# A change to a kernel

A Trainium2 kernel in raw Bass. Each change is traced through the code before it is run; then its result is given, and at the end why.

## The inputs

From the reference program:

~~~python
kernel_name = 'mk_hybrid_d1_jaxref_r8_7be352'
~~~

The reference program's inputs, by name, type and shape:

~~~text
L0_attn_a_x: float32 [2, 512, 256]
L0_attn_a_qkv: float32 [256, 768]
L0_attn_a_o_proj: float32 [256, 256]
L0_attn_a_gamma: float32 [256]
L0_attn_a_beta: float32 [256]
L0_attn_b_D_param: float32 [256]
L0_attn_b_log_dt: float32 [256]
L0_attn_b_A_real_log: float32 [256, 8]
L0_attn_b_A_imag: float32 [256, 8]
L0_attn_b_C_re: float32 [256, 8]
L0_attn_b_C_im: float32 [256, 8]
L0_ffn_gate_w: float32 [256, 768]
L0_ffn_up_w: float32 [256, 768]
L0_ffn_down_w: float32 [768, 256]
L0_ffn_gate_scale: float32 [768]
L0_ffn_up_scale: float32 [768]
L0_ffn_down_scale: float32 [256]
~~~

## The kernel

This version passes the check below. Parts that the changes do not touch are left out, as marked.

~~~python
from contextlib import ExitStack
import numpy as np
import concourse.bass as bass
from concourse import mybir
F32 = mybir.dt.float32
F16 = mybir.dt.float16
BF16 = mybir.dt.bfloat16
U32 = mybir.dt.uint32
I32 = mybir.dt.int32
ALU = mybir.AluOpType
ACT = mybir.ActivationFunctionType
AX_X = mybir.AxisListType.X
# ... lines 13 to 24 left out
def hybrid_layer(nc, x, qkv, o_proj, gamma, beta, d_param, log_dt, a_real_log, a_imag, c_re, c_im,
                 gate_w, up_w, down_w, gate_scale, up_scale, down_scale, out):
    B, S, H = x.shape
    KEY = qkv.shape[1] // 3
    I = gate_w.shape[1]
    N = a_imag.shape[1]
    T = S // P
    C = H // P
    M = I // P
    K = B * T
    HN = C * N
    assert KEY == H and C == 2 and T == 4 and B == 2 and H * 2 == 512
    ctx = ExitStack()
    with ctx:
        def sb(name, shape, dt=F32):
            return ctx.enter_context(nc.sbuf_tensor(name, shape, dt))
        def sem(name):
            return ctx.enter_context(nc.semaphore(name))
# ... lines 43 to 46 left out
        x3 = x_plus
        x4 = x_in
        normed = sb("normed", [P, K, H])
# ... lines 50 to 56 left out
        xn_cols = sb("xn_cols", [P, B, C, S])
        g_cols = sb("g_cols", [P, B, C, S])
        v_rows = sb("v_rows", [P, B, T, H])
# ... lines 60 to 74 left out
        beyond = sb("beyond", [P, 4])
        down_scale_all = sb("down_scale_all", [P, H])
# ... lines 77 to 90 left out
        mean_var = sb("mean_var", [P, 4, K, 2])
        var_eps = sb("var_eps", [P, 5, K])
        rstd = sb("rstd", [P, 5, K])
        one_rstd = sb("one_rstd", [P, K])
        std = sb("std", [P, K])
        mean_rstd = sb("mean_rstd", [P, 4, K])
        neg_mean_rstd = sb("neg_mean_rstd", [P, 4, K])
# ... lines 98 to 100 left out
        h_head = sb("h_head", [P, C, S], F16)
        h_tail = sb("h_tail", [P, C, S], F16)
        silu_table = sb("silu_table", [P, 1])
        gated = sb("gated", [P, 2, S])
        FUSED = 4
        fused = sb("fused", [P, FUSED, S])
        f_head = sb("f_head", [P, M, S], F16)
        f_tail = sb("f_tail", [P, M, S], F16)
        s4d_in = sb("s4d_in", [P, 4, HN])
        e_in = sb("e_in", [P, HN + C])
        s4d = sb("s4d", [P, 40, HN + C])
        two_k = sb("two_k", [P, HN + C], I32)
        taps = sb("taps", [P, 2, C])
        taps_all = sb("taps_all", [P, 2, H])
        x_lag = sb("x_lag", [P, T, H])
        psum = ctx.enter_context(nc.psum_tensor("psum", [P, 8, 512], F32))
        x_loaded = [sem(f"x_loaded{n}") for n in range(K // 2)]
        q_loaded, k_loaded, v_loaded, wo_loaded = sem("q_loaded"), sem("k_loaded"), sem("v_loaded"), sem("wo_loaded")
        params_loaded, scales_loaded = sem("params_loaded"), sem("scales_loaded")
        a_loaded, c_loaded = sem("a_loaded"), sem("c_loaded")
        angle_ready, omega_loaded = sem("angle_ready"), sem("omega_loaded")
        w_loaded = [sem("gate_loaded"), sem("up_loaded"), sem("down_loaded")]
        down_scale_loaded = sem("down_scale_loaded")
        taps_spread, taps_loaded, out_stored = sem("taps_spread"), sem("taps_loaded"), sem("out_stored")
        pool_step = sem("pool_step")
        ident_ready, consts_ready = sem("ident_ready"), sem("consts_ready")
        params_turned, params_ready = sem("params_turned"), sem("params_ready")
        scales_turned, scales_ready = sem("scales_turned"), sem("scales_ready")
        dve_step = sem("dve_step")
# ... lines 130 to 136 stand in the diff
        wqk_made, wvo_made, wqk_ready, wvo_ready = sem("wqk_made"), sem("wvo_made"), sem("wqk_ready"), sem("wvo_ready")
        g_made, g_by_act, g_by_dve = sem("g_made"), sem("g_by_act"), sem("g_by_dve")
        v_made, v_by_act, v_by_dve = sem("v_made"), sem("v_by_act"), sem("v_by_dve")
        x_plus_ready = sem("x_plus_ready")
        scores_made, max_ready, probs_ready = sem("scores_made"), sem("max_ready"), sem("probs_ready")
        probs_turned, probs_cols_ready = sem("probs_turned"), sem("probs_cols_ready")
        attn_made, x1_ready = sem("attn_made"), sem("x1_ready")
        squares_ready, norms_made, norms_read = sem("squares_ready"), sem("norms_made"), sem("norms_read")
        x_plus_scales_ready = sem("x_plus_scales_ready")
        beyond_ready, beyond_summed, beyond_read = sem("beyond_ready"), sem("beyond_summed"), sem("beyond_read")
        fit_ready, bound_squared, bound_ready = sem("fit_ready"), sem("bound_squared"), sem("bound_ready")
        grid_ready, gate_up_ready, down_ready = sem("grid_ready"), sem("gate_up_ready"), sem("down_ready")
        down_rounded = sem("down_rounded")
        h_ready = [sem("h_first_ready"), sem("h_second_ready")]
        h_turned, h_head_ready, h_tail_ready = sem("h_turned"), sem("h_head_ready"), sem("h_tail_ready")
        gate_made, up_made, gated_ready = sem("gate_made"), sem("up_made"), sem("gated_ready")
        fused_ready, f_head_ready = sem("fused_ready"), sem("f_head_ready")
        f_tail_by_pool, f_tail_by_dve = sem("f_tail_by_pool"), sem("f_tail_by_dve")
# ... lines 155 to 162 stand in the diff
        BANK_V = [[2, 3], [4, 5]]
        BANK_S, BANK_PT, BANK_O = [6, 7], [2, 3], [0, 1]
        raws = (gate_raw, up_raw, down_raw)
        I_ALL = slice(0, C * I)
        def flat(tensor):
            return tensor[:].rearrange("p c n -> p (c n)")
        lifted = (flat(x2)[:, I_ALL], flat(scaled_down)[:, I_ALL], flat(down_raw))
        BANK_H, BANK_GATE, BANK_UP, BANK_DOWN = [4, 5], [6, 2], [7, 3], [0, 1]
        x_tiles = x.rearrange("b (t p) h -> p (b t) h", p=P)
        out_tiles = out.rearrange("b (t p) h -> p (b t) h", p=P)
        tile_of = [(b, t) for b in range(B) for t in range(T)]
        BANK_LAST = BANK_DOWN + BANK_H
        def down_columns(n, t):
            if n == 2 * B - 1:
                return psum[:, BANK_LAST[t], 0:H]
            return psum[:, BANK_DOWN[t // 2], H * (t % 2):H * (t % 2) + H]
        HALVES = (slice(0, S // 2), slice(S // 2, S))
        def parts_of(n, m):
            return enumerate(HALVES) if n == 2 * B - 1 and m == M - 1 else [(0, slice(0, S))]
        block = ctx.enter_context(nc.Block())
        @block.sync
        def _(sp):
            def load_x(n):
                sp.dma_start(x_in[:, 2 * n:2 * n + 2, :], x_tiles[:, 2 * n:2 * n + 2, :]).then_inc(x_loaded[n], 16)
            def load_chunks(to, array, loaded):
                sp.dma_start(to, array.rearrange("(c p) n -> p c n", p=P)).then_inc(loaded, 16)
            def load_rows(to, vectors, loaded):
                at = 0
                for vector in vectors:
# ... lines 192 to 207 left out
            sp.dma_start(down_scale_all[:], down_scale.partition_broadcast(P)).then_inc(down_scale_loaded, 16)
            def store(tiles):
                sp.dma_start(out_tiles[:, tiles, :], x4[:, tiles, :]).then_inc(out_stored, 16)
# ... lines 211 to 215 left out
            store(slice(T, T + 2))
            sp.wait_ge(x4_by_pool, T + 2)
            store(slice(T + 2, T + 3))
            sp.wait_ge(out_stored, 16 * (K // 2 + 1))
        @block.gpsimd
        def _(pool):
            count = [0]
            def step(ins):
                count[0] += 1
                ins.then_inc(pool_step, 1)
                pool.wait_ge(pool_step, count[0])
            step(pool.memset(ident[:], 0.0))
            pool.affine_select(out=ident[:], in_=ident[:], compare_op=ALU.not_equal, fill=1.0, base=0,
                               pattern=[[-1, P]], channel_multiplier=1).then_inc(ident_ready, 1)
            step(pool.memset(neg_half[:], -0.5))
            def load_s4d(n, array, loaded):
                pool.dma_start(s4d_in[:, n, :].rearrange("p (c n) -> p c n", c=C),
                               array.rearrange("(c p) n -> p c n", p=P)).then_inc(loaded, 16)
            def inverse_std(n, k, count=1, twice=False, negative_mean=False, with_std=False):
                pool.wait_ge(stats_ready[n], k + count)
                factor, eps = (1.0 + EPS, EPS * EPS) if twice else (1.0, EPS)
                mark(pool.tensor_scalar(var_eps[:, n, k:k + count], mean_var[:, n, k:k + count, 1], factor, eps, ALU.mult, ALU.add))
                if negative_mean:
                    mark(pool.tensor_scalar(mean_rstd[:, n, k:k + count], mean_var[:, n, k:k + count, 0], -1.0, 1.0,
                                            ALU.mult, ALU.mult))
                settle()
                power = pool.tensor_tensor(rstd[:, n, k:k + count], var_eps[:, n, k:k + count], neg_half[:, 0:count], ALU.pow)
                power.then_inc(rstd_ready[n], count)
# ... lines 244 to 254 stand in the diff
            def settle():
                pool.wait_ge(pool_step, count[0])
            at = lambda n: s4d[:, n, 0:HN]
            omega, cr, ci, decay = s4d_in[:, 1, :], s4d_in[:, 2, :], s4d_in[:, 3, :], at(7)
            def product(n, left, right, op=ALU.mult):
                mark(pool.tensor_tensor(at(n), left, right, op))
            def taps_begin():
                pool.wait_ge(c_loaded, 32)
                pool.wait_ge(magnitude_ready, 1)
                pool.wait_ge(trig_out, 1)
                product(17, at(14), at(16))
                product(19, at(12), at(12))
                settle()
                mark(pool.tensor_scalar(at(18), at(17), 1.0, 1.0, ALU.add, ALU.mult))
                mark(pool.tensor_scalar(at(19), at(19), -2.0, 1.0, ALU.mult, ALU.mult))
                settle()
                product(22, at(18), at(11))
                settle()
                product(20, at(18), at(19))
                product(24, ci, at(22))
                settle()
                product(21, at(20), at(17), ALU.add)
                product(23, cr, at(22))
                settle()
                product(25, cr, at(21))
                product(26, ci, at(21))
                mark(pool.tensor_scalar(at(35), at(21), 1.0, 1.0, ALU.add, ALU.mult))
                settle()
            def taps_middle():
                product(25, at(25), at(24), ALU.subtract)
                product(26, at(23), at(26), ALU.add)
# ... lines 286 to 292 left out
                product(34, at(33), at(34), ALU.add)
# ... lines 294 to 300 left out
                product(37, at(35), at(36), ALU.add)
                settle()
            def taps_end():
                parts = [s4d[:, n, 0:HN].rearrange("p (c n) -> p c n", c=C) for n in (33, 37)]
                width = N
                while width > 1:
                    width //= 2
                    for part in parts:
                        mark(pool.tensor_tensor(part[:, :, 0:width], part[:, :, 0:width], part[:, :, width:2 * width], ALU.add))
# ... lines 310 to 312 left out
                pool.tensor_tensor(taps[:, 0, :], s4d[:, 38, 0:C], d_params, ALU.add)
                pool.tensor_scalar(taps[:, 1, :], parts[1][:, :, 0], 2.0, 1.0, ALU.mult, ALU.mult).then_inc(taps_ready, 1)
            def constants():
# ... lines 316 to 320 left out
                step(pool.memset(mask[:], 0.0))
# ... lines 322 to 324 left out
            def x_plus_scales():
                step(pool.tensor_scalar(var_eps[:, 4, :], mean_var[:, 0, :, 1], EPS, 1.0, ALU.add, ALU.mult))
                step(pool.tensor_tensor(rstd[:, 4, :], var_eps[:, 4, :], neg_half[:], ALU.pow))
                pool.tensor_scalar(one_rstd[:], rstd[:, 4, :], 1.0, 1.0, ALU.add, ALU.mult)
                step(pool.tensor_tensor(mean_rstd[:, 0, :], mean_var[:, 0, :, 0], rstd[:, 4, :], ALU.mult))
                pool.tensor_scalar(neg_x_plus[:], mean_rstd[:, 0, :], -1.0, 1.0, ALU.mult,
                                   ALU.mult).then_inc(x_plus_scales_ready, 1)
            pieces = [slice(S * n, S * n + S) for n in range(C * I // S)]
            def round_weight(w, rounded, ready):
                pool.wait_ge(grid_ready, w + 1)
                for part in pieces:
                    mark(pool.tensor_tensor(lifted[w][:, part], flat(raws[w])[:, part], grid[w][:, part], ALU.add))
# ... lines 337 to 340 left out
            def angle_squares():
# ... lines 342 to 345 left out
                pool.tensor_scalar(at(15), at(10), -1.0, 1.0, ALU.mult, ALU.add)
                mark(pool.tensor_scalar(at(14), at(10), 2.0, 1.0, ALU.mult, ALU.mult))
                settle()
                pool.tensor_tensor(at(28), at(27), at(28), ALU.add).then_inc(angle_ready, 1)
# ... lines 350 to 357 left out
            inverse_std(1, 0, 2, negative_mean=True)
            taps_begin()
            pool.wait_ge(bound_squared, 1)
            pool.tensor_tensor(bound[:, 4, :], bound[:, 3, :], pos_half[:], ALU.pow).then_inc(bound_ready, 1)
            inverse_std(1, 2, 2, negative_mean=True)
            pool.wait_ge(fit_ready, 1)
            pool.wait_ge(down_rounded, 2)
            for m in range(M):
                pool.tensor_scalar(down16[:, m, :], down_q[:, m, :], bound[:, 6, m:m + 1], 1.0, ALU.mult,
                                   ALU.mult).then_inc(down_ready, 1)
            inverse_std(1, T, 2, negative_mean=True)
            taps_middle()
            inverse_std(1, T + 2, 2, negative_mean=True)
            taps_end()
            def tail(n, m):
                pool.wait_ge(f_head_ready, M * n + m + 1)
                pool.tensor_tensor(f_tail[:, m, :], fused[:, m % FUSED, :], f_head[:, m, :],
                                   ALU.subtract).then_inc(f_tail_by_pool, 1)
            def residual(n, new, old, tiles, ready):
                for k in tiles:
                    pool.wait_ge(down_read, K * n + k + 1)
                    pool.tensor_tensor(new[:, k, :], scaled_down[:, k, :], old[:, k, :], ALU.add).then_inc(ready, 1)
            def lag_tap(t):
                pool.wait_ge(taps_loaded, 1)
                pool.wait_ge(z2_ready, t + 1)
                pool.tensor_tensor(x_lag[:, t, :], normed[:, t, :], taps_all[:, 1, :], ALU.mult).then_inc(lag_ready, 1)
            for n in range(2 * B):
                first = T * (n - 1)
                if n in (1, 2):
# ... lines 387 to 399 stand in the diff
                    if n == 3:
                        pool.wait_ge(mean_back, T)
                        residual(1, x4, x3, range(T), x4_by_pool)
                    tail(n, POOL_TAILS[n][1])
                    tail(n, POOL_TAILS[n][2])
            pool.wait_ge(mean_back, T + 2)
            residual(1, x4, x3, (T, T + 2), x4_by_pool)
        @block.scalar
        def _(act):
            def turned(w):
                act.wait_ge(w_turned_pe, w + 1)
                act.activation(w_turned[:, w, :, :].rearrange("p c n -> p (c n)"), psum[:, BANK_WT[w], :],
                               ACT.Copy).then_inc(w_turned_ready, 1)
            def xn_chunk(b):
                act.wait_ge(params_ready, 1)
                act.wait_ge(z_turned, C * b + 1)
                act.activation(xn_cols[:, b, 0, :], psum[:, BANK_Z[b][0], :], ACT.Identity, scale=gammas[:, 0:1],
                               bias=betas[:, 0:1]).then_inc(xn_by_act, 1)
            def g_part(b):
                act.wait_ge(g_made, C * b + 1)
                act.activation(g_cols[:, b, 0, :], psum[:, BANK_G[b][0], :], ACT.Copy,
                               scale=float(KEY) ** -0.5).then_inc(g_by_act, 1)
            def v_part(b):
                act.wait_ge(v_made, 2 * b + 1)
                act.activation(v_rows[:, b, 0:2, :].rearrange("p t n -> p (t n)"), psum[:, BANK_V[b][0], :],
                               ACT.Copy).then_inc(v_by_act, 1)
            act.dma_start(e_in[:, 0:HN].rearrange("p (c n) -> p c n", c=C),
                          a_real_log.rearrange("(c p) n -> p c n", p=P)).then_inc(a_loaded, 16)
            with nc.allow_non_contiguous_dma(reason="256 time steps, one per partition"):
# ... lines 429 to 439 left out
            for k in range(T, K):
                act.wait_ge(shift_ready[0], k - T + 1)
                act.activation(normed[:, k, :], x_in[:, k, :], ACT.Identity, scale=rstd[:, 0, k:k + 1],
                               bias=neg_mean_rstd[:, 0, k:k + 1]).then_inc(z_by_act, 1)
# ... lines 444 to 461 left out
            def normalise(n, k, source):
                t = k % T
                act.wait_ge(shift_ready[n], k + 1)
                act.activation(h_rows[:, k % T, :], source[:, k, :], ACT.Identity, scale=rstd[:, n, k:k + 1],
                               bias=neg_mean_rstd[:, n, k:k + 1]).then_inc(h_ready[t // 2], 1)
# ... lines 467 to 508 left out
                               scale=gate_scales[:, m:m + 1]).then_inc(gated_ready, 1)
            def head(n, m):
                for part, cols in parts_of(n, m):
                    act.wait_ge(fused_ready, M * n + m + part + 1)
                    act.activation(f_head[:, m, cols], fused[:, m % FUSED, cols], ACT.Copy).then_inc(f_head_ready, 1)
            def copy_taps():
                act.wait_ge(taps_spread, 1)
                act.activation(taps_all[:].rearrange("p k h -> p (k h)"), psum[:, BANK_H[0], :],
                               ACT.Copy).then_inc(taps_loaded, 1)
            def z_rows(k):
                act.wait_ge(shift_ready[2], k + 1)
                act.activation(normed[:, k, :], x2[:, k, :], ACT.Identity, scale=rstd[:, 2, k:k + 1],
                               bias=neg_mean_rstd[:, 2, k:k + 1]).then_inc(z2_ready, 1)
            def put_mean_back(k):
                act.activation(x3[:, k, :], x3[:, k, :], ACT.Identity, scale=1.0,
                               bias=mean_var[:, 2, k, 0:1]).then_inc(mean_back, 1)
            for n in range(2 * B):
                tiles = range(T * (n - 1), T * n)
                if n >= 1:
                    copy_h(n, 1)
                gate(n, 0)
                gate(n, 1)
                head(n, 0)
                gate(n, 2)
                head(n, 1)
                if n == 0:
                    for k in (T, T + 1):
                        normalise(1, k, x1)
                if n in (1, 2):
# ... lines 538 to 543 stand in the diff
                if n in (1, 2):
                    z_rows(tiles[2])
                    z_rows(tiles[3])
                head(n, 2)
                if n == 0:
                    for k in (T + 2, T + 3):
                        normalise(1, k, x1)
                gate(n, 4)
                if n == 3:
                    put_mean_back(T)
                    put_mean_back(T + 2)
                head(n, 3)
                if n in (1, 2):
                    normalise(3, tiles[0], x3)
                    normalise(3, tiles[1], x3)
                if n == 0:
                    copy_taps()
                gate(n, 5)
                head(n, 4)
                if n < 3:
                    copy_h(n + 1, 0)
                if n in (1, 2):
                    normalise(3, tiles[2], x3)
                    normalise(3, tiles[3], x3)
                head(n, 5)
            act.wait_ge(x4_by_dve, 2)
            act.dma_start(out_tiles[:, K - 1, :], x4[:, K - 1, :]).then_inc(out_stored, 16)
        @block.vector
        def _(dve):
            count = [0]
            def step(ins):
                count[0] += 1
                ins.then_inc(dve_step, 1)
                dve.wait_ge(dve_step, count[0])
            def mark(ins):
                count[0] += 1
                ins.then_inc(dve_step, 1)
            def settle():
                dve.wait_ge(dve_step, count[0])
            def tile_stats(n, tiles, source):
                for k in tiles:
                    mark(dve.bn_stats(stats[:, n, k, :], source[:, k, :]))
                settle()
                for k in tiles:
                    dve.bn_aggr(mean_var[:, n, k, :], stats[:, n, k, :]).then_inc(stats_ready[n], 1)
            def normalise(tiles):
                for k in tiles:
                    dve.wait_ge(rstd_ready[0], k + 1)
                    dve.tensor_scalar(normed[:, k, :], x_in[:, k, :], mean_var[:, 0, k, 0:1], rstd[:, 0, k:k + 1],
# ... lines 593 to 596 left out
            def xn_chunk(b):
                dve.wait_ge(params_ready, 1)
                dve.wait_ge(z_turned, C * b + 2)
                dve.tensor_scalar(xn_cols[:, b, 1, :], psum[:, BANK_Z[b][1], :], gammas[:, 1:2], betas[:, 1:2],
                                  ALU.mult, ALU.add).then_inc(xn_by_dve, 1)
# ... lines 602 to 611 left out
            def exp_reduce():
                dve.wait_ge(a_loaded, 32)
                step(dve.tensor_scalar(st(0, W2), e_in[:], LOG2E, ROUND, ALU.mult, ALU.add))
                step(dve.tensor_scalar(st(0, W2), st(0, W2), -ROUND, None, ALU.add))
                step(dve.scalar_tensor_tensor(out=st(1, W2), in0=st(0, W2), scalar=-LN2_HI, in1=e_in[:], op0=ALU.mult, op1=ALU.add))
                step(dve.scalar_tensor_tensor(out=st(2, W2), in0=st(0, W2), scalar=-LN2_LO, in1=st(1, W2), op0=ALU.mult, op1=ALU.add))
                step(dve.tensor_scalar(st(4, W2), st(0, W2), -127.0, 128.0, ALU.max, ALU.min))
                dve.tensor_scalar(two_k[:], st(4, W2), 127.0, 2.0**23, ALU.add, ALU.mult).then_inc(tanh_in, 1)
            def exp_finish():
                dve.wait_ge(tanh_in, 1)
                dve.wait_ge(tanh_out, 1)
                step(dve.tensor_scalar(st(4, W2), st(3, W2), -1.0, 1.0, ALU.mult, ALU.add))
                step(dve.reciprocal(st(5, W2), st(4, W2)))
                step(dve.scalar_tensor_tensor(out=st(6, W2), in0=st(3, W2), scalar=1.0, in1=st(5, W2), op0=ALU.add, op1=ALU.mult))
                step(dve.tensor_tensor(st(7, W2), st(6, W2), two_k[:].bitcast(F32), ALU.mult))
# ... lines 627 to 634 left out
            def reduce_angle():
                step(dve.tensor_scalar(st(14), st(13), 1.0 / (2.0 * np.pi), ROUND, ALU.mult, ALU.add))
                step(dve.tensor_scalar(st(14), st(14), -ROUND, None, ALU.add))
                for part in TWO_PI:
                    step(dve.scalar_tensor_tensor(out=st(13), in0=st(14), scalar=-part, in1=st(13), op0=ALU.mult, op1=ALU.add))
# ... lines 640 to 643 left out
                dve.reciprocal(st(29), st(28)).then_inc(magnitude_ready, 1)
            def grid_begin(w):
                dve.wait_ge(w_loaded[w], 16)
                mark(dve.tensor_scalar(grid[w][:].bitcast(U32), flat(raws[w]).bitcast(U32), 0x7F800000, None, ALU.bitwise_and))
            def grid_end(w):
                settle()
                dve.tensor_scalar(grid[w][:], grid[w][:], 2.0**-6, 1.5 * 2.0**20, ALU.max, ALU.mult).then_inc(grid_ready, 1)
            halves = [slice(M * H // 2 * n, M * H // 2 * (n + 1)) for n in range(2)]
            def lift_down(half):
                dve.wait_ge(grid_ready, 3)
                part = halves[half]
                mark(dve.tensor_tensor(flat(down_raw)[:, part], flat(down_raw)[:, part], grid[2][:, part], ALU.add))
            def lower_down(half):
                settle()
                part = halves[half]
                dve.tensor_tensor(flat(down_q)[:, part], flat(down_raw)[:, part], grid[2][:, part],
                                  ALU.subtract).then_inc(down_rounded, 1)
            def largest_weight(w):
                rounded = (gate16, up16, down_q)[w]
                mark(dve.tensor_reduce(largest[:, w:w + 1], flat(rounded), AX_X, ALU.max, apply_absolute_value=True))
            def mark_beyond():
                settle()
                step(dve.tensor_reduce(largest[:, 3:4], largest[:, 0:3], AX_X, ALU.max))
                dve.tensor_scalar(beyond[:, 0:1], largest[:, 3:4], FP8_LARGEST, None, ALU.is_gt).then_inc(beyond_ready, 1)
            def void_beyond():
                dve.wait_ge(beyond_summed, 1)
                dve.tensor_scalar(beyond[:, 1:2], psum[:, BANK_H[0], 0:1], 0.0, 3e38, ALU.is_gt,
                                  ALU.mult).then_inc(beyond_read, 1)
# ... lines 672 to 678 stand in the diff
                dve.tensor_scalar(bound[:, 1, :], psum[:, BANK_NORMS, M:2 * M], 2.26, 5e-4, ALU.mult,
                                  ALU.add).then_inc(norms_read, 1)
            def bound_gate_up():
                dve.wait_ge(norms_read, 1)
                dve.wait_ge(scales_ready, 1)
                mark(dve.tensor_tensor(bound[:, 2, :], gate_scales, up_scales, ALU.mult))
                settle()
                mark(dve.tensor_tensor(bound[:, 2, :], bound[:, 2, :], bound[:, 2, :], ALU.mult))
                mark(dve.tensor_tensor(bound[:, 1, :], bound[:, 1, :], bound[:, 0, :], ALU.mult))
                settle()
                dve.scalar_tensor_tensor(out=bound[:, 3, :], in0=bound[:, 1, :], scalar=65536.0, in1=bound[:, 2, :],
                                         op0=ALU.mult, op1=ALU.mult).then_inc(bound_squared, 1)
            def fit_powers():
                dve.wait_ge(bound_ready, 1)
                step(dve.tensor_scalar(bound[:, 5, :].bitcast(U32), bound[:, 4, :].bitcast(U32), 0x7F800000, None, ALU.bitwise_and))
                step(dve.tensor_scalar(bound[:, 6, :], bound[:, 5, :], 2.0**-80, 2.0**-14, ALU.max, ALU.mult))
                step(dve.reciprocal(bound[:, 7, :], bound[:, 6, :]))
                dve.tensor_tensor(up_scales_fit[:], up_scales, bound[:, 7, :], ALU.mult).then_inc(fit_ready, 1)
            def h_tails(n, half):
                dve.wait_ge(h_head_ready, 2 * n + half + 1)
                dve.tensor_tensor(h_tail[:, :, HALVES[half]], psum[:, BANK_H[half], :].rearrange("p (c s) -> p c s", c=C),
                                  h_head[:, :, HALVES[half]], ALU.subtract).then_inc(h_tail_ready, 1)
            def row_max(k):
                dve.wait_ge(scores_made, k + 1)
                dve.tensor_reduce(neg_max[:, k:k + 1], psum[:, BANK_S[k % 2], 0:P * (k % T + 1)], AX_X, ALU.max,
                                  negate=True).then_inc(max_ready, 1)
            def attention_out(k):
                dve.wait_ge(probs_ready, k + 1)
                step(dve.reciprocal(inv_sum[:, k:k + 1], row_sum[:, k:k + 1]))
                dve.wait_ge(attn_made, k + 1)
                dve.wait_ge(x_plus_ready, k + 1)
                dve.scalar_tensor_tensor(out=x1[:, k, :], in0=psum[:, BANK_O[k % 2], 0:H], scalar=inv_sum[:, k:k + 1],
                                         in1=x_plus[:, k, :], op0=ALU.mult, op1=ALU.add).then_inc(x1_ready, 1)
# ... lines 712 to 753 left out
            attention_out(K - 2)
            h_tails(0, 0)
            h_tails(0, 1)
            attention_out(K - 1)
            dve.wait_ge(down_scale_loaded, 16)
            dve.wait_ge(gate_up_ready, 2)
            dve.wait_ge(down_rounded, 2)
            def ffn_scale(j):
                k, t = j % K, j % T
                dve.wait_ge(down_made, j // 2 + 1 if j < 3 * T else 3 * T // 2 + j % T + 1)
                dve.tensor_tensor(scaled_down[:, k, :], down_columns(j // T, t), down_scale_all[:], ALU.mult).then_inc(down_read, 1)
            def x2_stats(tiles):
                dve.wait_ge(x2_ready, tiles[-1] + 1)
                tile_stats(2, tiles, x2)
            def x3_stats(tiles):
                dve.wait_ge(x3_ready, tiles[-1] + 1)
                tile_stats(3, tiles, x3)
            def convolve(tiles):
                dve.wait_ge(taps_loaded, 1)
                for k in tiles:
                    dve.wait_ge(std_ready, k + 1)
                    dve.wait_ge(z2_ready, k + 1)
                    ins = dve.scalar_tensor_tensor(out=x3[:, k, :], in0=taps_all[:, 0, :], scalar=std[:, k:k + 1],
                                                   in1=normed[:, k, :], op0=ALU.add, op1=ALU.mult)
                    if k < T:
                        ins.then_inc(x3_ready, 1)
                    else:
                        mark(ins)
                if tiles[0] < T:
# ... lines 783 to 796 stand in the diff
                                             op0=ALU.mult, op1=ALU.mult).then_inc(fused_ready, 1)
            def tail(n, m):
                for part, cols in parts_of(n, m):
                    dve.wait_ge(f_head_ready, M * n + m + part + 1)
                    dve.tensor_tensor(f_tail[:, m, cols], fused[:, m % FUSED, cols], f_head[:, m, cols],
                                      ALU.subtract).then_inc(f_tail_by_dve, 1)
# ... lines 803 to 819 stand in the diff
                    tail(n, 0)
                    convolve(first)
                    x3_stats(first)
# ... lines 823 to 831 stand in the diff
                for m in range(M):
                    if n == 0 or m > 0:
# ... lines 834 to 839 stand in the diff
                        tail(n, m)
                    if n == 0 and m in POOL_TAILS[0]:
                        largest_weight(POOL_TAILS[0].index(m))
                if n == 0:
# ... lines 844 to 849 stand in the diff
            for t in (0, 1):
                ffn_scale(3 * T + t)
            add_x3(1)
            for t in (2, 3):
                ffn_scale(3 * T + t)
            add_x3(3)
        @block.tensor
        def _(pe):
            def column(bank, start, width):
                return psum[:, bank, start:start + width]
            pe.wait_ge(ident_ready, 1)
            def warm_up(times):
                for n in range(times):
                    pe.transpose(column(BANK_NORMS, 0, P), ident[:], ident[:])
            warm_up(WARM_UP)
            def turn_w(w, loaded):
                pe.wait_ge(loaded, 16)
                for kc in range(C):
                    for c in range(C):
                        last = pe.transpose(column(BANK_WT[w], kc * H + c * P, P),
                                            qkv_sb[:, c, w * KEY + kc * P:w * KEY + kc * P + P], ident[:])
                last.then_inc(w_turned_pe, 1)
            def fold(bank, left, right):
                for c in range(C):
                    for kc in range(C):
                        last = pe.matmul(column(bank, c * H, H), w_turned[:, left, kc, c * P:c * P + P], right(kc),
                                         start=(kc == 0), stop=(kc == C - 1))
                return last
            def turn_z(b, tiles=range(T)):
                for t in tiles:
                    pe.wait_ge(z_by_act if b else z_ready, t + 1)
                    for c in range(C):
                        turned = pe.transpose(column(BANK_Z[b][c], t * P, P), normed[:, T * b + t, c * P:c * P + P], ident[:])
# ... lines 883 to 963 left out
            def turn_h(n, half, first=False):
                pe.wait_ge(h_ready[half], n * 2 + 2)
                if not first:
# ... lines 967 to 990 left out
            turn_h(0, 0, first=True)
            turn_probs(K - 1)
            attend(K - 2)
            turn_h(0, 1, first=True)
            attend(K - 1)
            pe.wait_ge(gate_up_ready, 2)
            def gate_up(n, m):
                for w, banks, made, read in ((gate16, BANK_GATE, gate_made, gated_ready), (up16, BANK_UP, up_made, fused_ready)):
                    if m >= 2:
                        pe.wait_ge(read, n * M + (m - 1))
                    for part, ready in ((h_head, h_head_ready), (h_tail, h_tail_ready)):
                        for c in range(C):
                            if m == 0 and w is gate16 and c == 0:
                                pe.wait_ge(ready, 2 * n + 2)
                            last = pe.matmul(column(banks[m % 2], 0, S), w[:, c, m * P:m * P + P], part[:, c, :],
                                             start=(part is h_head and c == 0), stop=(part is h_tail and c == C - 1))
                    last.then_inc(made, 1)
            def gate_up_half(n, m, half):
                cols = HALVES[half]
                if half == 0:
                    pe.wait_ge(gated_ready, (n - 1) * M + (m + 5))
                    pe.wait_ge(fused_ready, (n - 1) * M + (m + 5))
                for part, ready in ((h_head, h_head_ready), (h_tail, h_tail_ready)):
                    pe.wait_ge(ready, 2 * n + (half + 1))
                    for w, banks, made in ((gate16, BANK_GATE, gate_made), (up16, BANK_UP, up_made)):
                        for c in range(C):
                            last = pe.matmul(column(banks[m % 2], cols.start, S // 2), w[:, c, m * P:m * P + P],
                                             part[:, c, cols], start=(part is h_head and c == 0),
                                             stop=(part is h_tail and c == C - 1), skip_group_check=True)
                        if half == 1 and part is h_tail:
                            last.then_inc(made, 1)
# ... lines 1022 to 1033 stand in the diff
                                         start=(m == 0 and (t % 2 == 0 or n == 2 * B - 1) and part is f_head),
                                         stop=(m == M - 1 and part is f_tail), skip_group_check=True)
                    if m == M - 1 and (t % 2 or n == 2 * B - 1):
                        last.then_inc(down_made, 1)
            def spread_taps():
                pe.wait_ge(taps_ready, 1)
                for k in range(2):
                    for c in range(C):
                        last = pe.matmul(column(BANK_H[0], k * H + c * P, P), taps[:, k, c:c + 1].to_broadcast([P, P]),
# ... lines 1043 to 1049 stand in the diff
                        gate_up_half(n, m, 1)
                    else:
                        gate_up(n, m)
                    if n == 0 and m == 4:
                        spread_taps()
                    if n == 3 and m == 0:
                        pe.wait_ge(beyond_ready, 1)
                        pe.matmul(column(BANK_H[0], 0, 1), ones[:], beyond[:, 0:1], start=True,
                                  stop=True).then_inc(beyond_summed, 1)
                    if m >= LAG:
                        down(n, m - LAG)
            for n in range(2 * B):
                ffn_pass(n)
                if n == 2 * B - 1:
                    break
                if n == 0:
                    pe.wait_ge(taps_loaded, 1)
                turn_h(n + 1, 0)
                down(n, M - 3)
                for m in HALVED[n + 1]:
                    gate_up_half(n + 1, m, 0)
                turn_h(n + 1, 1)
                down(n, M - 2)
                down(n, M - 1)
            down(2 * B - 1, M - 3)
            for t in range(T):
                for m in (M - 2, M - 1):
                    down(2 * B - 1, m, (t,))
_INS = ['x', 'qkv', 'o_proj', 'gamma', 'beta', 'd_param', 'log_dt', 'a_real_log', 'a_imag', 'c_re', 'c_im',
# ... lines 1079 to 1097 left out
~~~

## The check

Each version is built for the chip and then run in the instruction-level simulator with its race detector on. The run must end, and the outputs must be finite and agree with the reference within bounds. A version can fail by a data race, a semaphore race, a deadlock, NaN or inf, wrong values, a read of memory that it has not written, or a refusal by the build. The simulator fills memory that was never written with NaN and refuses most reads of bytes that still belong to an earlier tile.

## Change 1, to the kernel above

~~~diff
--- before.py
+++ after.py
@@ -130,7 +130,9 @@
         stats_ready = [sem(f"stats_ready{n}") for n in range(4)]
         rstd_ready = [sem(f"rstd_ready{n}") for n in range(4)]
         shift_ready = [sem(f"shift_ready{n}") for n in range(4)]
+        means_voided = sem("means_voided")
         std_ready, z2_ready, mean_back = sem("std_ready"), sem("z2_ready"), sem("mean_back")
+        first_lag_ready = sem("first_lag_ready")
         z_ready, z_by_act, z_turned = sem("z_ready"), sem("z_by_act"), sem("z_turned")
         xn_by_act, xn_by_dve = sem("xn_by_act"), sem("xn_by_dve")
         w_turned_pe, w_turned_ready = sem("w_turned_pe"), sem("w_turned_ready")
@@ -155,8 +157,10 @@
         down_made, down_read = sem("down_made"), sem("down_read")
         x2_ready, x3_ready, lag_ready, x4_by_pool, x4_by_dve = sem("x2_ready"), sem("x3_ready"), sem("lag_ready"), sem("x4_by_pool"), sem("x4_by_dve")
         tanh_in, tanh_out, trig_in, trig_out, magnitude_ready, taps_ready = sem("tanh_in"), sem("tanh_out"), sem("trig_in"), sem("trig_out"), sem("magnitude_ready"), sem("taps_ready")
-        POOL_TAILS = [(1, 3, 4), (1, 2, 4), (1, 2, 4), (1, 3, 4)]
+        POOL_TAILS = [(1, 3, 4), (1, 4), (1, 2, 4), (1, 3, 4)]
         DVE_TAILS = [tuple(m for m in range(M) if m not in tiles) for tiles in POOL_TAILS]
+        def tail_count(tails, n, m):
+            return sum(len(tiles) for tiles in tails[:n]) + tails[n].index(m) + 1
         BANK_WT, BANK_WQK, BANK_WVO, BANK_PARAMS, BANK_SCALES, BANK_NORMS = [4, 5, 3], 2, 3, 7, 4, 5
         BANK_Z = [[0, 1], [4, 5]]
         BANK_G = [[6, 7], [0, 1]]
@@ -244,11 +248,11 @@
                 if not negative_mean:
                     return
                 pool.wait_ge(rstd_ready[n], k + count)
+                pool.tensor_tensor(neg_mean_rstd[:, n, k:k + count], mean_rstd[:, n, k:k + count],
+                                   rstd[:, n, k:k + count], ALU.mult).then_inc(shift_ready[n], count)
                 if with_std:
                     pool.tensor_tensor(std[:, k:k + count], var_eps[:, n, k:k + count], rstd[:, n, k:k + count],
                                        ALU.mult).then_inc(std_ready, count)
-                pool.tensor_tensor(neg_mean_rstd[:, n, k:k + count], mean_rstd[:, n, k:k + count],
-                                   rstd[:, n, k:k + count], ALU.mult).then_inc(shift_ready[n], count)
             def mark(ins):
                 count[0] += 1
                 ins.then_inc(pool_step, 1)
@@ -387,13 +391,17 @@
                     residual(0, x2, x1, range(first, first + T), x2_ready)
                     inverse_std(2, first, 2, negative_mean=True, with_std=True)
                     inverse_std(2, first + 2, 2, negative_mean=True, with_std=True)
+                    if n == 2:
+                        pool.wait_ge(x3_ready, first + 2)
                     tail(n, POOL_TAILS[n][0])
                     inverse_std(3, first, 2, negative_mean=True)
-                    tail(n, POOL_TAILS[n][1])
+                    if n == 2:
+                        pool.wait_ge(x3_ready, first + 4)
+                        tail(n, 2)
                     inverse_std(3, first + 2, 2, negative_mean=True)
-                    tail(n, POOL_TAILS[n][2])
+                    tail(n, 4)
                     if n == 1:
-                        for t in range(T):
+                        for t in range(1, T):
                             lag_tap(t)
                 else:
                     tail(n, POOL_TAILS[n][0])
@@ -538,6 +546,7 @@
                     z_rows(tiles[0])
                     z_rows(tiles[1])
                 if n == 3:
+                    act.wait_ge(means_voided, 1)
                     for k in range(T):
                         put_mean_back(k)
                 gate(n, 3)
@@ -672,7 +681,7 @@
                 dve.wait_ge(beyond_read, 1)
                 step(dve.tensor_scalar(beyond[:, 2:3], beyond[:, 1:2], 3e38, None, ALU.mult))
                 step(dve.tensor_tensor(beyond[:, 3:4], beyond[:, 2:3], beyond[:, 2:3], ALU.subtract))
-                step(dve.tensor_scalar(down_scale_all[:], down_scale_all[:], beyond[:, 3:4], None, ALU.add))
+                dve.tensor_scalar(mean_var[:, 2, :, 0], mean_var[:, 2, :, 0], beyond[:, 3:4], None, ALU.add).then_inc(means_voided, 1)
             def read_norms():
                 dve.wait_ge(norms_made, 1)
                 mark(dve.tensor_scalar(bound[:, 0, :], psum[:, BANK_NORMS, 0:M], 2.26, 5e-4, ALU.mult, ALU.add))
@@ -783,14 +792,21 @@
                     return
                 settle()
                 for k in tiles:
-                    dve.wait_ge(lag_ready, k - T + 1)
-                    dve.tensor_tensor(x3[:, k, :], x3[:, k, :], x_lag[:, k - T, :], ALU.add).then_inc(x3_ready, 1)
+                    if k == T:
+                        dve.wait_ge(first_lag_ready, 1)
+                    else:
+                        dve.wait_ge(lag_ready, k - T)
+                    dve.scalar_tensor_tensor(out=x3[:, k, :], in0=x_lag[:, k - T, :], scalar=1.0, in1=x3[:, k, :],
+                                             op0=ALU.mult, op1=ALU.add).then_inc(x3_ready, 1)
+            def first_lag_tap():
+                dve.wait_ge(z2_ready, 1)
+                dve.tensor_tensor(x_lag[:, 0, :], normed[:, 0, :], taps_all[:, 1, :], ALU.mult).then_inc(first_lag_ready, 1)
             def fuse(n, m):
                 i = M * n + m
                 dve.wait_ge(gated_ready, i + 1)
                 dve.wait_ge(up_made, i + 1)
                 if m - FUSED in POOL_TAILS[n]:
-                    dve.wait_ge(f_tail_by_pool, M // 2 * n + POOL_TAILS[n].index(m - FUSED) + 1)
+                    dve.wait_ge(f_tail_by_pool, tail_count(POOL_TAILS, n, m - FUSED))
                 for _, cols in parts_of(n, m):
                     dve.scalar_tensor_tensor(out=fused[:, m % FUSED, cols], in0=psum[:, BANK_UP[m % 2], cols],
                                              scalar=up_scales_fit[:, m:m + 1], in1=gated[:, m % 2, cols],
@@ -803,17 +819,16 @@
             for n in range(2 * B):
                 if n >= 1:
                     h_tails(n, 1)
-                if n == 3:
-                    fuse(n, 0)
-                    void_beyond()
                 if n >= 1:
                     for j in range(T * (n - 1), T * n):
                         ffn_scale(j)
+                if n == 3:
+                    fuse(n, 0)
                 if n in (1, 2):
                     tiles = list(range(T * (n - 1), T * n))
                     first, second = tiles[:2], tiles[2:]
+                    x2_stats(first)
                     fuse(n, 0)
-                    x2_stats(first)
                     x2_stats(second)
                     fuse(n, 1)
                     fuse(n, 2)
@@ -823,9 +838,13 @@
                     fuse(n, 3)
                     convolve(second)
                     x3_stats(second)
+                    if n == 1:
+                        tail(n, 2)
                     fuse(n, 4)
                     tail(n, 3)
                     fuse(n, 5)
+                    if n == 1:
+                        first_lag_tap()
                     h_tails(n + 1, 0)
                     tail(n, 5)
                     continue
@@ -834,6 +853,7 @@
                         fuse(n, m)
                     if n == 3 and m == 1:
                         tail(n, 0)
+                        void_beyond()
                     if n == 0 and m == M - 1:
                         h_tails(1, 0)
                     if m in DVE_TAILS[n] and (n == 0 or m > 0):
@@ -844,6 +864,7 @@
                     mark_beyond()
             def add_x3(t):
                 k = T + t
+                dve.wait_ge(means_voided, 1)
                 dve.wait_ge(down_read, K + k + 1)
                 dve.scalar_tensor_tensor(out=x4[:, k, :], in0=scaled_down[:, k, :], scalar=mean_var[:, 2, k, 0:1],
                                          in1=x3[:, k, :], op0=ALU.add, op1=ALU.add).then_inc(x4_by_dve, 1)
@@ -1022,12 +1043,14 @@
             def down(n, m, tiles=range(T)):
                 later = 1 if n == 2 * B - 1 and m == M - 1 and tiles[0] >= T // 2 else 0
                 if m in POOL_TAILS[n]:
-                    pe.wait_ge(f_tail_by_pool, n * (M // 2) + (POOL_TAILS[n].index(m) + 1))
+                    pe.wait_ge(f_tail_by_pool, tail_count(POOL_TAILS, n, m))
                 else:
-                    pe.wait_ge(f_tail_by_dve, n * (M // 2) + (DVE_TAILS[n].index(m) + 1 + later))
+                    pe.wait_ge(f_tail_by_dve, tail_count(DVE_TAILS, n, m) + later)
                 pe.wait_ge(down_ready, m + 1)
                 if n == 0 and m == 0:
                     pe.wait_ge(x1_ready, K)
+                if n == 2 * B - 1 and m == 0:
+                    pe.wait_ge(beyond_read, 1)
                 for t in tiles:
                     for part in (f_head, f_tail):
                         last = pe.matmul(down_columns(n, t), part[:, m, t * P:t * P + P], down16[:, m, :],
@@ -1043,7 +1066,7 @@
                                          ident[:], start=True, stop=True)
                 last.then_inc(taps_spread, 1)
             LAG = 3
-            HALVED = [(), (0,), (0,), (0, 1)]
+            HALVED = [(), (), (), (0, 1)]
             def ffn_pass(n):
                 for m in range(M):
                     if m in HALVED[n]:
~~~

### Trace

1. Hunks in order.
 - Two semaphores, `means_voided` and `first_lag_ready`.
 - `POOL_TAILS[1]` becomes (1, 4); `tail_count` is new.
 - `inverse_std` issues `neg_mean_rstd` before `std`.
 - Pool: two `x3_ready` waits at n == 2, tail(2, 2) now under `if n == 2`, `lag_tap` over 1..3.
 - ScalarE waits on `means_voided`.
 - `void_beyond` writes `mean_var[:, 2, :, 0]` instead of `down_scale_all`.
 - `convolve` waits on two lag semaphores and uses `scalar_tensor_tensor`; `first_lag_tap` fills `x_lag[:, 0]`.
 - `fuse` uses `tail_count`.
 - DVE: `ffn_scale` before fuse(3, 0), `x2_stats(first)` before fuse(n, 0), tail(1, 2) and `first_lag_tap` added, `void_beyond` moved to n = 3, m = 1.
 - `add_x3` waits on `means_voided`.
 - PE: `down` uses `tail_count` and waits on `beyond_read`; `HALVED` is empty for n = 1, 2.

2. Tail counts. Pool tiles are (1,3,4), (1,4), (1,2,4), (1,3,4); DVE tiles are (0,2,5), (0,2,3,5), (0,3,5), (0,2,5). Pool issues at n=1: tail 1 (count 4), tail 4 (count 5). At n=2: 1, 2, 4, giving 6, 7, 8. At n=3: 9, 10, 11. `tail_count` gives 3+1, 3+2, 5+1 and so on, which agree. DVE at n=1 issues 0, 2, 3, 5, giving 4..7; at n=2 0, 3, 5, giving 8..10; at n=3 0, 2, then 5 in two halves, giving 11, 12, 13, 14. `down(3, 5)` waits for 13 + later, so 13 or 14. Exact, and issue order matches index order.

3. Reuse of `fused`. fuse(1, 4) takes slot 0, last read by DVE's own tail(1, 0), which waited for the head; it waits for `up_made` of gate_up(1, 4), which PE issues after down(1, 0), which waited for that tail. fuse(1, 5) takes slot 1 and waits for pool count 4. Tile 2 of pass 1 sits in slot 2, next written by fuse(2, 2), which waits for `up_made` of gate_up(2, 2); PE issues that after down(1, 2), which waited for DVE's tail(1, 2). fuse(3, 0) overwrites the slot of pool's tail(2, 4): `ffn_scale` now precedes it and waits on `down_made` of pass 2, whose down(2, 4) waited for pool count 8. The order is stronger than before.

4. Could the removed half passes leave PE unordered? gate_up(1, 0) has m < 2, so no wait on bank 6 or 7 readers. Bank 6 was read by gate(0, 4), bank 7 by fuse(0, 4). Before ffn_pass(1), PE ran down(0, 4), waiting for pool's tail(0, 4), which waited for head, which waited for `fused_ready`, which followed `gated_ready`. The chain covers both banks. The operands: for m == 0 the gate loop waits `h_head_ready` and `h_tail_ready` at 2n + 2 = 4, both halves. turn_h(2, 1) writes bank 5, last read by copy_h(1, 1) and h_tails(1, 1); the same 2n + 2 waits cover those. Part of `turn_h` is left out, but removing a wait cannot make it hang. For n = 3, (0, 1) still pairs half 0 and half 1.

5. `inverse_std`. `neg_mean_rstd` reads `mean_rstd`, settled, and `rstd`, waited for. `std` reads `var_eps` and `rstd`, likewise. ScalarE waits on shift, DVE on `std_ready`; no reader uses one for the other in the printed lines.

6. Lag row 0. `first_lag_tap` waits `z2_ready` 1 and reads `taps_all`, for which `convolve` already waited `taps_loaded` on this engine. Tile k = 4 waits `first_lag_ready` 1. Pool writes rows 1, 2, 3, giving `lag_ready` 1, 2, 3; k = 5, 6, 7 wait for 1, 2, 3. Each row has its writer and the count fits. The new op computes x_lag * 1.0 + x3, the same value, after `settle()`.

7. Do pool's new waits close a cycle? At n = 2, `first` = 4, so it waits for 6 before tail(2, 1). DVE reaches convolve(4, 5) after fuse(2, 0..2) and tail(2, 0). Those need PE gate_up 0..2 and ScalarE's gate 0, 1, head 0, gate 2; z_rows(4), (5) need shifts pool issued before the wait. PE first needs tail(2, 1) in down(2, 1) at m = 4, after gate_up(2, 4). DVE needs it only in fuse(2, 5). Then the wait for 8: convolve(6, 7) follows fuse(2, 3), needing gate_up(2, 3) at m = 3, and z_rows(6), (7), which ScalarE issues after gate(2, 3). PE needs tail(2, 2) at m = 5 after gate_up(2, 5). `inverse_std(3, 6)` comes after tail(2, 2); ScalarE wants its shift only after copy_h(3, 0), which PE reaches once down(2, 2) is done. No cycle.

8. DVE order. x2_stats(first) before fuse(1, 0) needs pool's residual, which needs only `down_read` 1..4, already issued. tail(1, 2) waits head(1, 2), which ScalarE reaches after z_rows(2), (3); their shifts come before pool's tail(1, 1). PE needs DVE count 5 for down(1, 2) at m = 5. fuse(1, 4) needs gate_up(1, 4), issued at m = 4 after down(1, 0). It moves. For n = 3, `ffn_scale(8..11)` needs pass 2 downs, which need nothing of fuse(3, 0).

9. `void_beyond` on bank 4. PE writes column 0 after gate_up_half(3, 0, 1), then down(3, 0) writes bank 4 for t = 2. The DVE read formerly came before tail(3, 0); now it follows, so `f_tail_by_dve` no longer covers it. `if n == 2 * B - 1 and m == 0: pe.wait_ge(beyond_read, 1)` does. PE reaches that at m = 3; DVE reaches the read after fuse(3, 1) and tail(3, 0), both served by m = 0 and 1. Banks 0 and 1 are still guarded, since `ffn_scale` precedes tail(3, 0).

10. The in-place write of `mean_var[:, 2, :, 0]`. Pool reads that column in `inverse_std(2, ...)`; shift then z_rows then `z2_ready` 8 is waited by convolve, before pass 3. Its DVE writer `bn_aggr` is ordered through pool's `stats_ready` wait and `std_ready`. Later readers: `put_mean_back` on 0..3, 4, 6, after ScalarE's wait, and `add_x3(1)`, `add_x3(3)`, each with a wait. The `beyond` operand is made by `step`. With no weight beyond the limit it adds 0; with one, all eight tiles get NaN as before. `put_mean_back` waits after head(3, 1); DVE needs gate 1 and head 0 only, both earlier, so no hang. The VectorE operands are SBUF fp32 with 8 strided elements, legal by element alignment as the Trainium skill's SBUF page states.

11. WAR on `f_head` and `f_tail` in pass 3. head(3, 0) follows fuse(3, 0), which follows `up_made` and all pass 2 downs. Pool's tail(3, 1) follows head(3, 1). Closed. Two more semaphores and no new buffers.

12. Weighing. Counts, cycles and values all close. The riskiest new access is down(3, 0)'s write of bank 4 against the relocated `void_beyond` read, closed by PE's `beyond_read` wait; next the `mean_var` update, closed by `means_voided`. The forecast is that the version passes.

Verdict before the run: it passes the check (chance of passing: 88 in 100).

### Result

The version passed the check. It also gave the right result on a Trainium2 chip.

## Why change 1 passed

A near version failed with a data race:

~~~text
PsumBankConflict: PSUM bank conflict (core 0): PE WRITE(psum) and the earlier DVE READ(psum) both use PSUM bank 4, partitions 0-31, and nothing orders them: the earlier instruction is DVE instruction #211 and engine PE is only synchronized with DVE instructions through #210.
[cut]
~~~

From that version to this one:

~~~diff
--- before.py
+++ after.py
@@ -1050,4 +1050,6 @@
                 if n == 0 and m == 0:
                     pe.wait_ge(x1_ready, K)
+                if n == 2 * B - 1 and m == 0:
+                    pe.wait_ge(beyond_read, 1)
                 for t in tiles:
                     for part in (f_head, f_tail):
~~~

The place where it could most easily break is PSUM bank 4 in pass 3. `void_beyond` reads `psum[:, BANK_H[0], 0:1]`, and `BANK_H[0]` is 4. `down(3, 0)` writes the same bank at t = 2, because `BANK_LAST[t]` runs 0, 1, 4, 5.

In the passing kernel before the change, DVE ran `void_beyond()` before `tail(3, 0)`. PE's wait on `f_tail_by_dve` for tile 0 therefore also covered the read. The change places `void_beyond()` directly after `tail(n, 0)`, so that wait now stops one instruction short.

The added `pe.wait_ge(beyond_read, 1)`, in `down` for n = 3 and m = 0, closes the gap. The increment sits on the reading instruction itself. It closes no cycle: DVE reaches the read after `fuse(3, 1)` and `tail(3, 0)`, while PE waits only at m = 3.

The near version lacks exactly this wait. Its message says PE is synchronized only through DVE #210 while #211 reads bank 4. Likely #210 is `tail(3, 0)`, #211 is the read in `void_beyond`, and the writer is `down(3, 0)`; the message names no source lines.

The rule comes from the message and from the Trainium skill's PSUM page: two engines must not touch one bank and quadrant at once, whatever the columns. The near version on a chip was not run.

The trace in hindsight. Step 9 decided it: it saw that `tail(3, 0)` now precedes the read, so "`f_tail_by_dve` no longer covers it", and named the `beyond_read` wait that does. The near version's message confirms that gap.

Recounted: Pool tail totals 3, 5, 8, 11; DVE totals 3, 7, 10, 14, the last with tile 5 in two halves; `lag_ready` 1 to 3 for k = 5 to 7; voided means reach tiles 0 to 4 and 6 on ScalarE and 5 and 7 on DVE.

Step 4 rested partly on `turn_h`, whose body is left out. The pass settles the doubts about cycles in steps 7, 8 and 10 for the simulator, and the separate chip run gave the right result.

To carry over. When a PSUM read is moved behind the instruction whose semaphore another engine waits on, check that engine's next write to the same bank for a wait that reaches the read itself.
